# A change to a kernel

A Trainium2 kernel in raw Bass. Each change is traced through the code before it is run; then its result is given, and at the end why.

## The reference

~~~python
import numpy as np
import jax
import jax.numpy as jnp
def _softmax(x, axis=-1):
    return jax.nn.softmax(x, axis=axis)
def _gelu(x):
    return jax.nn.gelu(x, approximate=True)
def _silu(x):
    return jax.nn.silu(x)
def _sigmoid(x):
    return jax.nn.sigmoid(x)
def _layernorm(x, axis=-1, eps=1e-05):
    m = jnp.mean(x, axis=axis, keepdims=True)
    v = jnp.var(x, axis=axis, keepdims=True)
    return (x - m) / jnp.sqrt(v + eps)
def _scatter_add(tgt, idx, src, axis=0):
    return tgt.at[idx].add(src)
def _segment_sum(src, seg, n):
    return jax.ops.segment_sum(src, seg, n)
kernel_name = 'mk_macaron_d1_jaxref_r4_942f94'
def setup_inputs(seed: int=0):
    np.random.seed(seed)
    _w = jnp.asarray
    def _L0_attn_setup():
        import jax, jax.numpy as jnp
        import numpy as np
        D = 256
        M = 16
        H = D // M
        EPS = 1e-05
        def _rmsnorm(x, w, eps=EPS):
            var = jnp.mean(jnp.square(x), axis=-1, keepdims=True)
            return x * jax.lax.rsqrt(var + eps) * w
        key = jax.random.key(seed)
        ks = jax.random.split(key, 5)
        B, T = (4, 256)
        x = jax.random.normal(ks[0], (B, T, D), dtype=jnp.float32)
        norm_w = jnp.ones((D,), dtype=jnp.float32)
        s = 1.0 / np.sqrt(D)
        W_v = jax.random.uniform(ks[1], (D, D), dtype=jnp.float32, minval=-s, maxval=s)
        W_a = jax.random.uniform(ks[2], (H * M * (M + 1), D), dtype=jnp.float32, minval=-s, maxval=s)
        W_out = jax.random.uniform(ks[3], (D, D), dtype=jnp.float32, minval=-s, maxval=s)
        return {'x': x, 'norm_w': norm_w, 'W_v': W_v, 'W_a': W_a, 'W_out': W_out}
    _L0_attn_in = _L0_attn_setup()
    def _L0_ffn_setup():
        import jax, jax.numpy as jnp
        import numpy as np
        D, H, E, K, S = (256, 512, 8, 2, 1)
        B, L = (4, 512)
        key = jax.random.key(seed)
        ks = jax.random.split(key, 9)
        std = 0.02
        return {'x': jax.random.normal(ks[0], (B, L, D), dtype=jnp.float32), 'router_w': jax.random.normal(ks[1], (E, D), dtype=jnp.float32) * std, 'experts_bias': jnp.zeros((E,), dtype=jnp.float32), 'w1': jax.random.normal(ks[2], (E, D, H), dtype=jnp.float32) * std, 'w3': jax.random.normal(ks[3], (E, D, H), dtype=jnp.float32) * std, 'w2': jax.random.normal(ks[4], (E, H, D), dtype=jnp.float32) * std, 'sw1': jax.random.normal(ks[5], (S, D, H), dtype=jnp.float32) * std, 'sw3': jax.random.normal(ks[6], (S, D, H), dtype=jnp.float32) * std, 'sw2': jax.random.normal(ks[7], (S, H, D), dtype=jnp.float32) * std}
    _L0_ffn_in = _L0_ffn_setup()
    _d = {'L0_attn_x': _L0_attn_in['x'], 'L0_attn_norm_w': _L0_attn_in['norm_w'], 'L0_attn_W_v': _L0_attn_in['W_v'], 'L0_attn_W_a': _L0_attn_in['W_a'], 'L0_attn_W_out': _L0_attn_in['W_out'], 'L0_ffn_router_w': _L0_ffn_in['router_w'], 'L0_ffn_experts_bias': _L0_ffn_in['experts_bias'], 'L0_ffn_w1': _L0_ffn_in['w1'], 'L0_ffn_w3': _L0_ffn_in['w3'], 'L0_ffn_w2': _L0_ffn_in['w2'], 'L0_ffn_sw1': _L0_ffn_in['sw1'], 'L0_ffn_sw3': _L0_ffn_in['sw3'], 'L0_ffn_sw2': _L0_ffn_in['sw2']}
    _x0 = _d['L0_attn_x']
    _d['L0_attn_x'] = jax.random.normal(jax.random.fold_in(jax.random.key(seed), 1), (8, 512, 256), dtype=_x0.dtype)
    del _x0
    return _d
def reference(L0_attn_x, L0_attn_norm_w, L0_attn_W_v, L0_attn_W_a, L0_attn_W_out, L0_ffn_router_w, L0_ffn_experts_bias, L0_ffn_w1, L0_ffn_w3, L0_ffn_w2, L0_ffn_sw1, L0_ffn_sw3, L0_ffn_sw2):
    def _L0_attn_ref(x, norm_w, W_v, W_a, W_out):
        import jax, jax.numpy as jnp
        import numpy as np
        D = 256
        M = 16
        H = D // M
        EPS = 1e-05
        def _rmsnorm(x, w, eps=EPS):
            var = jnp.mean(jnp.square(x), axis=-1, keepdims=True)
            return x * jax.lax.rsqrt(var + eps) * w
        B, T, _ = x.shape
        h = _rmsnorm(x, norm_w)
        v = (h @ W_v.T).reshape(B, T, H, M)
        gate_logits = (h @ W_a.T).reshape(B, T, H, M, M + 1)
        gates = jax.nn.softmax(gate_logits, axis=-1)
        a0 = gates[..., 0]
        A = gates[..., 1:]
        A_t = jnp.moveaxis(A, 1, 0)
        u_t = jnp.moveaxis(a0 * v, 1, 0)
        def step(state, inp):
            At, ut = inp
            new = jnp.einsum('bhij,bhj->bhi', At, state) + ut
            return (new, new)
        init = jnp.zeros((B, H, M), dtype=x.dtype)
        _, ys = jax.lax.scan(step, init, (A_t, u_t))
        h_out = jnp.moveaxis(ys, 0, 1).reshape(B, T, D)
        return x + h_out @ W_out.T
    def _L0_ffn_ref(x, router_w, experts_bias, w1, w3, w2, sw1, sw3, sw2):
        import jax, jax.numpy as jnp
        import numpy as np
        D, H, E, K, S = (256, 512, 8, 2, 1)
        B, L = (4, 512)
        b, l, d = x.shape
        xf = x.reshape(-1, d)
        sg = jnp.einsum('td,sdh->tsh', xf, sw1)
        su = jnp.einsum('td,sdh->tsh', xf, sw3)
        shared_out = jnp.einsum('tsh,shd->td', jax.nn.silu(sg) * su, sw2)
        logits = xf @ router_w.T + experts_bias
        rw, sel = jax.lax.top_k(logits, K)
        rw = jax.nn.softmax(rw.astype(jnp.float32), axis=-1).astype(x.dtype)
        cw = (jax.nn.one_hot(sel, E, dtype=x.dtype) * rw[..., None]).sum(axis=1)
        g = jnp.einsum('td,edh->teh', xf, w1)
        u = jnp.einsum('td,edh->teh', xf, w3)
        eo = jax.nn.silu(g) * u
        moe_out = jnp.einsum('te,teh,ehd->td', cw, eo, w2)
        return (moe_out + shared_out).reshape(b, l, d)
    x = L0_attn_x
    x = x + 0.5 * _L0_ffn_ref(_layernorm(x, axis=-1), L0_ffn_router_w, L0_ffn_experts_bias, L0_ffn_w1, L0_ffn_w3, L0_ffn_w2, L0_ffn_sw1, L0_ffn_sw3, L0_ffn_sw2)
    x = x + _L0_attn_ref(_layernorm(x, axis=-1), L0_attn_norm_w, L0_attn_W_v, L0_attn_W_a, L0_attn_W_out)
    x = x + 0.5 * _L0_ffn_ref(_layernorm(x, axis=-1), L0_ffn_router_w, L0_ffn_experts_bias, L0_ffn_w1, L0_ffn_w3, L0_ffn_w2, L0_ffn_sw1, L0_ffn_sw3, L0_ffn_sw2)
    return x
_drawn_inputs = setup_inputs
def setup_inputs(seed=0):
    import zlib
    import numpy as np
    out = dict(_drawn_inputs(seed))
    spreads = {'L0_attn_norm_w': (1.0, 0.6), 'L0_ffn_experts_bias': (0.0, 0.8)}
    factors = {'L0_attn_W_v': 3.719,
     'L0_attn_W_a': 7.025,
     'L0_attn_W_out': 3.529,
     'L0_ffn_router_w': 5.204,
     'L0_ffn_w1': 4.477,
     'L0_ffn_w3': 4.433,
     'L0_ffn_w2': 4.428,
     'L0_ffn_sw1': 3.185,
     'L0_ffn_sw3': 3.133,
     'L0_ffn_sw2': 3.151}
    for name, (base, spread) in spreads.items():
        noise = np.random.default_rng([zlib.crc32(name.encode()), seed]).standard_normal(out[name].shape)
        drawn = base * np.exp(spread * noise) if base else spread * noise
        out[name] = jnp.asarray(drawn.astype(out[name].dtype))
    for name, factor in factors.items():
        out[name] = (out[name] * factor).astype(out[name].dtype)
    return out
~~~

## The kernel

This version passes the check below. Parts that the changes do not touch are left out, as marked.

~~~python
from contextlib import ExitStack
import concourse.bass as bass
from concourse import mybir
F32 = mybir.dt.float32
F16 = mybir.dt.float16
I32 = mybir.dt.int32
U32 = mybir.dt.uint32
ALU = mybir.AluOpType
ACT = mybir.ActivationFunctionType
AX = mybir.AxisListType
P = 128
BATCH, TIME, D = 8, 512, 256
STEPS = P // BATCH
TILES = TIME // STEPS
KD = D // P
HID = 512
HC = HID // P
NE = 8
ITEM = 256
SHARED = BATCH * TIME // ITEM
SPARSE = 2 * BATCH * TIME // ITEM + NE - 1
HEADS, M = 16, 16
GATE = M * (M + 1)
ROW = GATE + M
WS = 64.0
AS = 4.0
EPS = 1e-5
WEXP = 2 * (2 * KD * HID + HC * D)
O1H, O1L = 0, KD * HID
# ... lines 30 to 43 stand in the diff
        w = base + o_hi
        last = dve.scalar_tensor_tensor(out=g.wf[:, w + PART:w + 2 * PART], in0=raw[:, n * PART:(n + 1) * PART],
                                        scalar=WS, in1=g.wf[:, w:w + PART], op0=ALU.mult, op1=ALU.subtract)
    return last
# ... lines 48 to 56 left out
def load_inputs(nc, g, a):
    with ExitStack() as ctx:
        sem = lambda n: ctx.enter_context(nc.semaphore(n))
        x_in, small_in, iotas, tri, ident_z, consts, shared_in, shared_hi = map(sem, (
            "x_in", "small_in", "iotas", "tri", "ident_z", "consts", "shared_in", "shared_hi"))
        block = ctx.enter_context(nc.Block())
        @block.sync
        def _(sp):
# ... lines 65 to 72 left out
            sp.wait_ge(x_in, 16 * BATCH)
        @block.gpsimd
        def _(pool):
# ... lines 76 to 78 left out
                                   a["router_w"][:, k * P:(k + 1) * P].rearrange("e p -> p e")).then_inc(small_in, 16)
                pool.dma_start(g.nw, a["norm_w"].rearrange("(k p) -> p k", p=P)).then_inc(small_in, 16)
            pool.dma_start(g.bias, a["bias"].partition_broadcast(P)).then_inc(small_in, 16)
# ... lines 82 to 98 stand in the diff
            act.activation(g.rw[:, 0], g.rw_raw, ACT.Copy, scale=WS).then_inc(consts, 1)
            act.wait_ge(shared_in, 48)
            split_weights_high(act, g, NE * WEXP, staged(g, NE), ALL_PARTS).then_inc(shared_hi, 1)
        @block.vector
        def _(dve):
# ... lines 104 to 113 stand in the diff
def tile_statistics(g, dve, t, stat):
    dve.bn_stats(g.stats[:, bass.ds(t * 6, 6)], g.x2[:, bass.ds(t * D, D)]).then_inc(stat, 1)
def mean_and_variance(g, dve, stat):
    dve.wait_ge(stat, TILES)
    for t in range(TILES):
        last = dve.bn_aggr(g.mv3[:, t], g.stats[:, t * 6:(t + 1) * 6])
    last.then_inc(stat, 1)
    dve.wait_ge(stat, TILES + 1)
def refined_rsqrt(dve, out, root, value, eps, tmp, then):
    then(dve.reciprocal(out, root))
    then(dve.tensor_tensor(tmp, out, out, ALU.mult))
    then(dve.scalar_tensor_tensor(out=tmp, in0=value, scalar=eps, in1=tmp, op0=ALU.add, op1=ALU.mult))
    then(dve.tensor_scalar(tmp, tmp, -0.5, 1.5, ALU.mult, ALU.add))
# ... lines 127 to 132 stand in the diff
        w = g.work
        rows = [w[:, r * 512:(r + 1) * 512] for r in range(2)]
# ... lines 135 to 137 left out
        yst = [g.late[:, 8192 + r * 512:8704 + r * 512] for r in range(2)]
        gat = [g.late[:, r * D:(r + 1) * D] for r in range(GATHERS)]
        spare = [[w, 0, 1024], [g.late, 8192, 9472], [w, 3072, 4096]]
        def temp(n):
            for s in spare:
                if s[1] + n <= s[2]:
                    s[1] += n
                    return s[0][:, s[1] - n:s[1]]
            raise ValueError("no room")
# ... lines 147 to 149 left out
        member = temp(128).bitcast(F16)
        cum, slot_of, prod = temp(256), temp(256), temp(256)
# ... lines 152 to 158 stand in the diff
        gp, up_, yp = (g.psum[:, 0:2], g.psum[:, 2:4], g.psum[:, 4:6])
        tp, rp = g.psum[:, 6], g.psum[:, 7]
        tbank = [b.bitcast(F16).rearrange("p (l k t) -> p l k t", l=2, k=KD) for b in (tp, g.psum[:, 4])]
        router_ps = rp[:, 0:256]
# ... lines 163 to 177 stand in the diff
            stored = sem("stored")
# ... lines 179 to 198 stand in the diff
            def transposes(src, bank, done):
                for l in range(2):
                    for k in range(KD):
                        for s in range(2):
                            last = pe.transpose(bank[:, l, k, s * P:(s + 1) * P], src((s * 2 + l) * D + k * P), g.ident16)
                last.then_inc(done, 1)
            def token_rows(n):
# ... lines 206 to 211 left out
            def router(n, par):
                pe.wait_ge(r_xt, n + 1)
                for s in range(2):
                    col = n * 2 * NE + s * NE
                    i = 0
                    for k in range(KD):
                        for lx, lw in ((0, 0), (0, 1), (1, 0)):
                            last = pe.matmul(router_ps[:, bass.ds(col, NE)], xt[par][:, lx, k, s * P:(s + 1) * P],
# ... lines 220 to 230 left out
            router(SHARED - 1, 1)
            def ranks():
# ... lines 233 to 244 stand in the diff
                m = 2 * gi + h
                if h == 0:
                    pe.wait_ge(xt_ok, gi + 1)
                if not (isinstance(gi, int) and gi == 0):
                    pe.wait_ge(hid_ok, m - 1)
                for ps, o_hi, o_lo in ((gp, O1H, O1L), (up_, O3H, O3L)):
                    for c in range(2):
                        i = 0
                        for k in range(KD):
                            for lx, o in ((0, o_hi), (0, o_lo), (1, o_hi)):
                                off = o + k * HID + (2 * h + c) * P
                                last = pe.matmul(ps[:, h, c * ITEM:(c + 1) * ITEM], g.wf[:, bass.ds(wbase + off, P)],
# ... lines 257 to 259 left out
            def down(gi, par, h, wbase):
                m = 2 * gi + h
                pe.wait_ge(h_lo, m + 1)
                i = 0
                for c in range(2):
                    for lh, o in ((0, O2H), (0, O2L), (1, O2H)):
                        for s in range(2):
                            off = o + (2 * h + c) * D
                            last = pe.matmul(yp[:, par, s * D:(s + 1) * D],
                                             hb[2 * par + h][:, lh, c, s * P:(s + 1) * P],
                                             g.wf[:, bass.ds(wbase + off, D)],
                                             start=(h == 0 and i == 0), stop=(h == 1 and c == 1 and lh == 1),
                                             skip_group_check=True)
                            i += 1
                last.then_inc(dn_done, 1)
            def item(gi, par, wu, wd, rows_next, y_free):
                up(gi, par, 0, wu)
                rows_next()
                if wd is not None:
                    y_free()
                    down(gi - 1, 1 - par, 0, wd)
                up(gi, par, 1, wu)
                if wd is not None:
                    down(gi - 1, 1 - par, 1, wd)
            ws = NE * WEXP
            nothing = lambda: None
            shared_rows(0, 0)
            item(0, 0, ws, None, lambda: shared_rows(1, 1), nothing)
# ... lines 288 to 299 stand in the diff
            def expert(par):
                return pe.snap(reg[par], min_val=0, max_val=NE - 1) * WEXP
            pe.wait_ge(slots_ok, 1)
            if first:
                pe.wait_ge(split_lo, len(in_turn))
            else:
                pe.wait_ge(w_back, 16)
# ... lines 307 to 313 stand in the diff
                    load_expert(n + 1, 1 - par)
                item(gi, par, cur, before, ahead, lambda: pe.wait_ge(y_sh, gi - 2))
# ... lines 316 to 332 stand in the diff
                load_expert(n + 1, 0)
# ... lines 334 to 347 stand in the diff
            act.activation(g.std, g.mv3[:, :, 1], ACT.Sqrt, bias=g.eps, scale=1.0).then_inc(std, 1)
            def router(n, par):
# ... lines 350 to 352 left out
                act.activation(xt[par].rearrange("p l k t -> p (l k t)"), tbank[par].rearrange("p l k t -> p (l k t)"),
                               ACT.Copy).then_inc(r_xt, 1)
# ... lines 355 to 363 left out
            with act.Fori(1, SHARED // 2 - 1) as q:
                router(2 * q, 0)
                row_high(2 * q + 2, 0)
                router(2 * q + 1, 1)
# ... lines 368 to 376 stand in the diff
                    act.wait_ge(g.raw_in[u[1]], 48)
# ... lines 378 to 387 stand in the diff
                    act.wait_ge(up_done, last_up)
                act.activation(xt[par].rearrange("p l k t -> p (l k t)"), tbank[0].rearrange("p l k t -> p (l k t)"),
                               ACT.Copy).then_inc(xt_ok, 1)
            def half(gi, par, h):
                m = 2 * gi + h
                act.wait_ge(up_done, m + 1)
                if not (isinstance(gi, int) and gi == 0):
                    act.wait_ge(h_lo, m - 1)
                act.activation(hid[h], gp[:, h], ACT.Tanh, scale=0.5 / WS).then_inc(tanh_ok, 1)
# ... lines 397 to 402 left out
            def item(gi, par, nxt, y_copy):
                half(gi, par, 0)
                if nxt:
                    x_high(gi + 1, 1 - par, None if isinstance(gi, int) and gi == 0 else 2 * gi)
                hid_high(gi, par, 0)
                half(gi, par, 1)
                hid_high(gi, par, 1)
                y_copy()
            def y_stage(gi, par, n, first):
                act.wait_ge(dn_done, 2 * gi + 2)
                if not first:
                    act.wait_ge(y_out[par], first_free(n))
                act.activation(yst[par], yp[:, par], ACT.Copy).then_inc(y_sp, 1)
            def first_free(nh):
# ... lines 417 to 448 stand in the diff
                with dve.Fori(0, TILES // 8) as q:
                    for n in range(8):
                        tile_statistics(g, dve, 8 * q + n, stat)
                mean_and_variance(g, dve, stat)
            dve.engine_nop().then_inc(var_ok, 1)
            chain = [0]
            def then(ins):
                ins.then_inc(rt, 1)
                chain[0] += 1
                dve.wait_ge(rt, chain[0])
            dve.wait_ge(std, 1)
            refined_rsqrt(dve, g.rstd, g.std, g.mv3[:, :, 1], EPS, g.ms, then)
            def normalise(n, par):
                for s in range(2):
                    t = 2 * n + s
                    last = dve.tensor_scalar(hid[par][:, s * D:(s + 1) * D], g.x2[:, bass.ds(t * D, D)],
# ... lines 465 to 518 left out
            def slots():
# ... lines 520 to 528 left out
            def tiles():
                passed3 = passed.rearrange("p (n e) -> p n e", e=NE)
                then(dve.tensor_tensor(passed3, g.iota[:, NE + SHARED:].unsqueeze(2).broadcast_to((P, SPARSE, NE)),
# ... lines 532 to 542 stand in the diff
                dve.scalar_tensor_tensor(out=hid[h], in0=hid[h], scalar=1.0, in1=gp[:, h], op0=ALU.add, op1=ALU.mult).then_inc(s_ok, 1)
                dve.wait_ge(s_ok, m + 1)
                dve.scalar_tensor_tensor(out=hid[h], in0=hid[h], scalar=AS / (2 * WS * WS), in1=up_[:, h],
                                         op0=ALU.mult, op1=ALU.mult).then_inc(hid_ok, 1)
            def hid_low(gi, par, h):
                m = 2 * gi + h
                dve.wait_ge(h_hi, m + 1)
                dve.tensor_tensor(hb[2 * par + h][:, 1].rearrange("p c t -> p (c t)"), hid[h],
                                  hb[2 * par + h][:, 0].rearrange("p c t -> p (c t)"), ALU.subtract).then_inc(h_lo, 1)
            def add_y(gi, n, par):
                dve.wait_ge(dn_done, 2 * gi + 2)
                xs = g.x2[:, bass.ds(n * 2 * D, 2 * D)]
                dve.scalar_tensor_tensor(out=xs, in0=yp[:, par], scalar=0.5 / (WS * AS), in1=xs,
                                         op0=ALU.mult, op1=ALU.add).then_inc(y_sh, 1)
            def item(gi, par, add, extra=(None, None)):
                half(gi, par, 0)
                hid_low(gi, par, 0)
                if extra[0]:
                    extra[0]()
                half(gi, par, 1)
                hid_low(gi, par, 1)
                if add is not None:
                    add_y(gi - 1, add, 1 - par)
                if extra[1]:
                    extra[1]()
            item(0, 0, None, (best_logits, best_experts))
# ... lines 569 to 633 stand in the diff
                for k in range(2):
                    n = 2 * t + k
                    r = n % GATHERS
                    if n >= GATHERS:
                        pool.wait_ge(added, n - GATHERS + 1)
                    pool.indirect_dma_start(gat[r], None, g.outs,
                                            bass.IndirectOffsetOnAxis(ap=g.slot[:, k * TILES + t:k * TILES + t + 1], axis=0)
# ... lines 641 to 648 stand in the diff
                    load_weight(sp, a, KEPT - 1 - n // 3, n % 3, piece[n % 2], piece_in[n % 2])
# ... lines 650 to 681 stand in the diff
                                     g.x[b * STEPS:(b + 1) * STEPS, r * per_round:(r + 1) * per_round]).then_inc(stored, 16)
                sp.wait_ge(stored, 16 * BATCH * (TILES // per_round))
# ... lines 684 to 688 left out
def attention(nc, g, a):
    with ExitStack() as ctx:
        def sem(n):
            return ctx.enter_context(nc.semaphore(f"att_{n}"))
        w = g.work
        at = [0]
# ... lines 695 to 713 left out
        raw = [over[:, r * 512:(r + 1) * 512] for r in range(4)]
        late = g.late.bitcast(F16)
# ... lines 716 to 728 left out
        raw_in = [sem(f"raw_in{r}") for r in range(4)]
# ... lines 730 to 737 left out
        y_out, y_in = sem("y_out"), sem("y_in")
# ... lines 739 to 977 left out
            def then(ins):
                ins.then_inc(rc, 1)
                chain[0] += 1
                dve.wait_ge(rc, chain[0])
# ... lines 982 to 1085 left out
def build(nc, a, out):
    g = Core()
    with ExitStack() as ctx:
        def sb(name, shape, dt):
            return ctx.enter_context(nc.sbuf_tensor(name, shape, dt))[:]
        g.x2 = sb("x_tokens", [P, TILES * D], F32)
        g.x = g.x2.rearrange("p (n d) -> p n d", d=D)
        g.wf = sb("expert_weights", [P, (NE + 1) * WEXP], F16)
        late_words = 2 * KD * HEADS * GATE // 2 + 2 * KD * D
        g.late = sb("gate_weights", [P, late_words], F32)
        g.xn = g.late[:, 0:TILES * D]
        g.xn16 = g.xn.bitcast(F16)
        g.work_words = 6144
        g.work = sb("work", [P, g.work_words], F32)
# ... lines 1100 to 1102 left out
        g.before = sb("before", [P, P], F16)
        g.rw_raw = sb("router_raw", [P, KD, NE], F32)
        g.rw = sb("router_weights", [P, 2, KD, NE], F16)
        g.nw = sb("norm_weights", [P, KD], F32)
# ... lines 1107 to 1113 stand in the diff
        g.mv3 = g.mv.rearrange("p (t c) -> p t c", c=2)
        g.std, g.rstd, g.rms, g.ms, g.hs, g.xa, g.xb, g.hb = (sb(n, [P, TILES], F32) for n in (
            "std", "rstd", "rms", "ms", "hs", "xa", "xb", "hb"))
        g.cw = sb("expert_shares", [P, 2 * TILES], F32)
        g.slot = sb("slots_of_tokens", [P, 2 * TILES], U32)
# ... lines 1119 to 1131 stand in the diff
        ffn(nc, g, "f1", a, None)
        attention(nc, g, a)
# ... lines 1134 to 1152 left out
~~~

## The check

Each version is built for the chip and then run in the instruction-level simulator with its race detector on. The run must end, and the outputs must be finite and agree with the reference within bounds. A version can fail by a data race, a semaphore race, a deadlock, NaN or inf, wrong values, a read of memory that it has not written, or a refusal by the build. The simulator fills memory that was never written with NaN and refuses most reads of bytes that still belong to an earlier tile.

## Change 1, to the kernel above

~~~diff
--- before.py
+++ after.py
@@ -30,14 +30,29 @@
 O3H, O3L = 2 * KD * HID, 3 * KD * HID
 O2H, O2L = 4 * KD * HID, 4 * KD * HID + HC * D
 KEPT = 2
-EARLY = 12
-GATHERS = 16
+GATHERS = 12
+ROUND = 8
+SLOT_TILES = SPARSE * ITEM // P
+PAIRS = 2 * TILES
+CHUNK = 16
 PART = KD * HID
 class Core:
     pass
 def split_weights_high(act, g, base, raw, parts):
     for n, o_hi in enumerate(parts):
         last = act.activation(g.wf[:, base + o_hi:base + o_hi + PART], raw[:, n * PART:(n + 1) * PART], ACT.Copy, scale=WS)
+    return last
+def scale_weights(act, raw, parts):
+    n = len(parts) * PART
+    return act.activation(raw[:, 0:n], raw[:, 0:n], ACT.Copy, scale=WS)
+def split_scaled(act, pool, g, base, raw, parts, high):
+    for n, o_hi in enumerate(parts):
+        w = base + o_hi
+        if high:
+            last = act.activation(g.wf[:, w:w + PART], raw[:, n * PART:(n + 1) * PART], ACT.Copy)
+        else:
+            last = pool.tensor_tensor(g.wf[:, w + PART:w + 2 * PART], raw[:, n * PART:(n + 1) * PART],
+                                      g.wf[:, w:w + PART], ALU.subtract)
     return last
 def split_weights_low(dve, g, base, raw, parts):
     for n, o_hi in enumerate(parts):
@@ -82,17 +97,20 @@
             pool.memset(g.ident, 0.0).then_inc(ident_z, 1)
             pool.memset(g.ones, 1.0).then_inc(ident_z, 1)
             pool.memset(g.before, 1.0).then_inc(ident_z, 1)
-            pool.memset(g.zeros, 0.0).then_inc(tri, 1)
             pool.memset(g.eps, EPS).then_inc(tri, 1)
             pool.iota(g.iota_i[:, 0:NE], pattern=[[1, NE]], base=0, channel_multiplier=0).then_inc(iotas, 1)
             pool.iota(g.iota_i[:, NE:NE + SHARED], pattern=[[ITEM, SHARED]], base=0, channel_multiplier=0).then_inc(iotas, 1)
-            pool.iota(g.iota_i[:, NE + SHARED:], pattern=[[1, SPARSE]], base=0, channel_multiplier=0).then_inc(iotas, 1)
+            c = NE + SHARED + SPARSE
+            pool.iota(g.iota_i[:, NE + SHARED:c], pattern=[[1, SPARSE]], base=0, channel_multiplier=0).then_inc(iotas, 1)
+            pool.iota(g.iota_i[:, c:c + TILES], pattern=[[P, TILES]], base=-BATCH * TIME // 2,
+                      channel_multiplier=1).then_inc(iotas, 1)
+            pool.iota(g.iota_i[:, c + TILES:c + TILES + P], pattern=[[1, P]], base=0, channel_multiplier=0).then_inc(iotas, 1)
             pool.wait_ge(ident_z, 3)
             pool.affine_select(out=g.ident, in_=g.ident, compare_op=ALU.not_equal, fill=1.0, base=0,
                                pattern=[[-1, P]], channel_multiplier=1).then_inc(tri, 1)
             pool.affine_select(out=g.before, in_=g.before, compare_op=ALU.is_gt, fill=0.0, base=0,
                                pattern=[[1, P]], channel_multiplier=-1).then_inc(tri, 1)
-            pool.wait_ge(tri, 4)
+            pool.wait_ge(tri, 3)
         @block.scalar
         def _(act):
             act.wait_ge(small_in, 16 * (KD + 2))
@@ -104,10 +122,13 @@
             dve.wait_ge(consts, 1)
             dve.scalar_tensor_tensor(out=g.rw[:, 1], in0=g.rw_raw, scalar=WS, in1=g.rw[:, 0],
                                      op0=ALU.mult, op1=ALU.subtract)
-            dve.wait_ge(iotas, 3)
-            dve.tensor_copy(g.iota, g.iota_i)
+            dve.wait_ge(iotas, 5)
+            c = NE + SHARED + SPARSE
+            dve.tensor_copy(g.iota, g.iota_i[:, 0:c])
+            dve.tensor_copy(g.token, g.iota_i[:, c:c + TILES])
+            dve.tensor_copy(g.lanes, g.iota_i[:, c + TILES:c + TILES + P])
             dve.tensor_scalar(g.nws, g.nw, WS, None, ALU.mult)
-            dve.wait_ge(tri, 4)
+            dve.wait_ge(tri, 3)
             dve.tensor_copy(g.ident16, g.ident)
             dve.wait_ge(shared_hi, 1)
             split_weights_low(dve, g, NE * WEXP, staged(g, NE), ALL_PARTS)
@@ -127,6 +148,7 @@
     then(dve.tensor_tensor(out, out, tmp, ALU.mult))
 def ffn(nc, g, tag, a, out):
     first, final = a is not None, out is not None
+    early = 12 if first else 8
     with ExitStack() as ctx:
         def sem(n):
             return ctx.enter_context(nc.semaphore(f"{tag}_{n}"))
@@ -152,7 +174,11 @@
         fills = temp(NE * SHARED)
         ntile, tend, count = temp(NE), temp(NE), temp(NE)
         passed = temp(SPARSE * NE)
-        slot_f, ediff = temp(64), temp(32)
+        ediff = temp(32)
+        slot_f, slot_a, slot_b = (g.late[:, 9472 + n * PAIRS:9472 + (n + 1) * PAIRS] for n in range(3))
+        lane_hot = [v.bitcast(F16).rearrange("p (c l) -> p c l", l=P) for v in (w[:, 0:1024], w[:, 3072:4096])]
+        tile_hot = [g.late[:, 8192 + r * 640:8192 + r * 640 + CHUNK * SLOT_TILES // 2].bitcast(F16).rearrange(
+            "p (c a) -> p c a", a=SLOT_TILES) for r in range(2)]
         logit3, best3, besti3 = (v.rearrange("p (t e) -> p t e", e=NE) for v in (logit, best, besti))
         chosen3 = chosen.rearrange("p (k t) -> p k t", k=2)
         cum3 = cum.rearrange("p (e t) -> p e t", e=NE)
@@ -163,15 +189,14 @@
         def xn_part(n, l):
             return g.xn16[:, bass.ds(n * 4 * D, 4 * D)].rearrange("p (s l d) -> p s l d", s=2, l=2)[:, :, l]
         (stat, var_ok, std, r_rows, r_t, r_xt, r_hi, r_lo, r_mm, rt, diff_ok, e_ok, member_ok, rank_ok, slots_ok,
-         scattered, t_done, xt_ok, up_done, tanh_ok, s_ok, hid_ok, h_hi, h_lo, dn_done, y_sh, y_sp,
+         lanes_ok, tiles_ok, inv_ok, tok_ok, xn_saved, t_done, xt_ok, up_done, tanh_ok, s_ok, hid_ok, h_hi, h_lo, dn_done, y_sh, y_sp,
          added) = map(sem, (
              "stat", "var_ok", "std", "r_rows", "r_t", "r_xt", "r_hi", "r_lo", "r_mm", "rt", "diff_ok", "e_ok",
-             "member_ok", "rank_ok", "slots_ok", "scattered", "t_done", "xt_ok", "up_done",
+             "member_ok", "rank_ok", "slots_ok", "lanes_ok", "tiles_ok", "inv_ok", "tok_ok", "xn_saved", "t_done", "xt_ok", "up_done",
              "tanh_ok", "s_ok", "hid_ok", "h_hi", "h_lo", "dn_done", "y_sh", "y_sp", "added"))
         if first:
-            zeroed, w_saved, split_hi, split_lo, new_stat = map(sem, (
-                "zeroed", "w_saved", "split_hi", "split_lo", "new_stat"))
-            piece_in = [sem("piece_in0"), sem("piece_in1")]
+            w_saved, scaled, split_hi, split_lo, new_stat = map(sem, ("w_saved", "scaled", "split_hi", "split_lo", "new_stat"))
+            piece_in = [g.raw_in[NE - 1], g.raw_in[NE - 2]]
         else:
             w_back = sem("w_back")
         if final:
@@ -179,20 +204,27 @@
         rows_sp = [sem("rows_sp0"), sem("rows_sp1")]
         y_out = [sem("y_out0"), sem("y_out1")]
         gat_in = g.gat_in
-        gathers_before = 0 if first else 2 * TILES // GATHERS
+        def gathers_with(r):
+            return len(range(r, PAIRS, GATHERS))
         piece = [w[:, 0:PART], g.late[:, 8192:8192 + PART]]
         n_whole, n_pieces = NE - KEPT, 3 * KEPT
-        units = {item: [] for item in range(EARLY)}
+        units = {item: [] for item in range(SHARED)}
         for n in range(n_whole):
-            units[3 + n].append(("expert", NE - 1 - n))
+            units[(0, 0, 1, 1, 2, 3)[n]].append(("expert", NE - 1 - n))
         for n in range(n_pieces):
-            units[EARLY - 5 + n if n < 2 else EARLY - 4 + n // 2].append(("piece", n))
-        in_turn = [u for item in range(EARLY) for u in units[item]]
+            units[7 + n // 2].append(("piece", n))
+        in_turn = [u for item in range(SHARED) for u in units[item]]
         def unit(u):
             kind, n = u
             if kind == "expert":
                 return in_turn.index(u), n * WEXP, staged(g, n), ALL_PARTS
             return in_turn.index(u), (KEPT - 1 - n // 3) * WEXP, piece[n % 2], ALL_PARTS[n % 3:n % 3 + 1]
+        slot_f_all = g.late[:, 9472:9472 + SLOT_TILES]
+        def tile_one_hot(eng, c, n):
+            j = c * CHUNK + n
+            t = j % TILES
+            return eng.tensor_scalar(tile_hot[c % 2][:, n], g.lanes[:, 0:SLOT_TILES], slot_a[:, j:j + 1],
+                                     g.token[:, t:t + 1], ALU.is_equal, ALU.mult)
         block = ctx.enter_context(nc.Block())
         @block.tensor
         def _(pe):
@@ -233,12 +265,20 @@
                 pe.wait_ge(member_ok, 1)
                 pe.matmul(rp[:, 0:256], g.before, member, start=True, stop=True)
                 pe.matmul(rp[:, 256:512], g.ones, member, start=True, stop=True).then_inc(rank_ok, 1)
+            def tokens_of_slots(c):
+                pe.wait_ge(lanes_ok, c + 1)
+                pe.wait_ge(tiles_ok, c + 1)
+                for n in range(CHUNK):
+                    last = pe.matmul(rp[:, 0:SLOT_TILES], lane_hot[c % 2][:, n], tile_hot[c % 2][:, n],
+                                     start=(c == 0 and n == 0), stop=((c + 1) * CHUNK == PAIRS and n == CHUNK - 1),
+                                     skip_group_check=True)
+                last.then_inc(inv_ok, 1)
             def shared_rows(gi, n):
                 if not (isinstance(gi, int) and gi == 0):
                     pe.wait_ge(xt_ok, gi)
                 transposes(token_rows(n), tbank[0], t_done)
             def sparse_rows(gi, half, par):
-                pe.wait_ge(rows_sp[par], 16 * (half - EARLY // 2) + 16)
+                pe.wait_ge(rows_sp[par], 32 * (half - early // 2) + 32)
                 pe.wait_ge(xt_ok, gi)
                 transposes(lambda c: rows[par].bitcast(F16)[:, c:c + P], tbank[0], t_done)
             def up(gi, par, h, wbase):
@@ -288,12 +328,18 @@
             item(1, 1, ws, ws, lambda: shared_rows(2, 2), nothing)
             ranks()
             item(2, 0, ws, ws, lambda: shared_rows(3, 3), nothing)
-            with pe.Fori(0, (EARLY - 4) // 2) as q:
-                m, n = 2 * q + 3, 2 * q + 4
-                item(m, 1, ws, ws, lambda: shared_rows(m + 1, m + 1), lambda: pe.wait_ge(y_sh, m - 2))
-                item(n, 0, ws, ws, lambda: shared_rows(n + 1, n + 1), lambda: pe.wait_ge(y_sh, n - 2))
-            gi = EARLY - 1
-            item(gi, 1, ws, ws, lambda: sparse_rows(EARLY, EARLY // 2, 0), lambda: pe.wait_ge(y_sh, gi - 2))
+            for n in range(3, 7):
+                item(n, n % 2, ws, ws, lambda: shared_rows(n + 1, n + 1), lambda: pe.wait_ge(y_sh, n - 2))
+                if n >= 5:
+                    tokens_of_slots(2 * (n - 5))
+                    tokens_of_slots(2 * (n - 5) + 1)
+            if early > 8:
+                with pe.Fori(0, (early - 8) // 2) as q:
+                    m, n = 2 * q + 7, 2 * q + 8
+                    item(m, 1, ws, ws, lambda: shared_rows(m + 1, m + 1), lambda: pe.wait_ge(y_sh, m - 2))
+                    item(n, 0, ws, ws, lambda: shared_rows(n + 1, n + 1), lambda: pe.wait_ge(y_sh, n - 2))
+            gi = early - 1
+            item(gi, 1, ws, ws, lambda: sparse_rows(early, early // 2, 0), lambda: pe.wait_ge(y_sh, gi - 2))
             reg = [pe.alloc_register(f"{tag}_expert{r}") for r in range(2)]
             def load_expert(n, par):
                 pe.reg_load(reg[par], g.texp[0:1, bass.ds(n, 1)])
@@ -307,7 +353,7 @@
             load_expert(0, 0)
             before = ws
             for n in range(3):
-                gi, par = EARLY + n, n % 2
+                gi, par = early + n, n % 2
                 cur = expert(par)
                 def ahead():
                     sparse_rows(gi + 1, (gi + 1) // 2, 1 - par)
@@ -316,17 +362,17 @@
                 before = cur
             with pe.Fori(0, (SPARSE - 5) // 2) as q:
                 n = 2 * q + 3
-                gi = EARLY + n
+                gi = early + n
                 before, cur = expert(0), expert(1)
                 def ahead_of_even():
-                    sparse_rows(gi + 1, q + EARLY // 2 + 2, 0)
+                    sparse_rows(gi + 1, q + early // 2 + 2, 0)
                     load_expert(n + 1, 0)
                 def ahead_of_odd():
-                    sparse_rows(gi + 2, q + EARLY // 2 + 2, 1)
+                    sparse_rows(gi + 2, q + early // 2 + 2, 1)
                     load_expert(n + 2, 1)
                 item(gi, 1, cur, before, ahead_of_even, lambda: pe.wait_ge(y_sp, n - 2))
                 item(gi + 1, 0, expert(0), cur, ahead_of_odd, lambda: pe.wait_ge(y_sp, n - 1))
-            n, gi = SPARSE - 2, EARLY + SPARSE - 2
+            n, gi = SPARSE - 2, early + SPARSE - 2
             before, cur = expert(0), expert(1)
             def ahead_of_last():
                 sparse_rows(gi + 1, (gi + 1) // 2, 0)
@@ -334,14 +380,18 @@
             item(gi, 1, cur, before, ahead_of_last, lambda: pe.wait_ge(y_sp, n - 2))
             last_e = expert(0)
             g0 = gi + 2
-            item(gi + 1, 0, last_e, cur, lambda: shared_rows(g0, EARLY), lambda: pe.wait_ge(y_sp, n - 1))
-            item(g0, 1, ws, last_e, lambda: shared_rows(g0 + 1, EARLY + 1), lambda: pe.wait_ge(y_sp, n))
-            item(g0 + 1, 0, ws, ws, lambda: shared_rows(g0 + 2, EARLY + 2), lambda: pe.wait_ge(y_sp, n + 1))
-            item(g0 + 2, 1, ws, ws, lambda: shared_rows(g0 + 3, EARLY + 3), lambda: pe.wait_ge(y_sp, n + 2))
-            item(g0 + 3, 0, ws, ws, nothing, lambda: pe.wait_ge(y_sh, EARLY + 1))
-            pe.wait_ge(y_sh, EARLY + 2)
-            down(g0 + 3, 0, 0, ws)
-            down(g0 + 3, 0, 1, ws)
+            item(gi + 1, 0, last_e, cur, lambda: shared_rows(g0, early), lambda: pe.wait_ge(y_sp, n - 1))
+            item(g0, 1, ws, last_e, lambda: shared_rows(g0 + 1, early + 1), lambda: pe.wait_ge(y_sp, n))
+            item(g0 + 1, 0, ws, ws, lambda: shared_rows(g0 + 2, early + 2), lambda: pe.wait_ge(y_sp, n + 1))
+            item(g0 + 2, 1, ws, ws, lambda: shared_rows(g0 + 3, early + 3), lambda: pe.wait_ge(y_sp, n + 2))
+            for m in range(3, SHARED - early - 1):
+                item(g0 + m, 1 - m % 2, ws, ws, lambda: shared_rows(g0 + m + 1, early + m + 1),
+                     lambda: pe.wait_ge(y_sh, early + m - 2))
+            m = SHARED - early - 1
+            item(g0 + m, 0, ws, ws, nothing, lambda: pe.wait_ge(y_sh, early + m - 2))
+            pe.wait_ge(y_sh, early + m - 1)
+            down(g0 + m, 0, 0, ws)
+            down(g0 + m, 0, 1, ws)
         @block.scalar
         def _(act):
             act.wait_ge(var_ok, 1)
@@ -368,9 +418,6 @@
                 row_high(2 * q + 3, 1)
             router(SHARED - 2, 0)
             router(SHARED - 1, 1)
-            if first:
-                act.dma_start(g.slots.rearrange("(n p) d -> p n d", p=P),
-                              g.zeros.unsqueeze(1).broadcast_to((P, SPARSE * ITEM // P, D))).then_inc(zeroed, 16)
             def split(u):
                 n, base, raw, parts = unit(u)
                 if u[0] == "expert":
@@ -378,10 +425,12 @@
                     if u[1] + 2 < NE:
                         act.wait_ge(split_lo, in_turn.index(("expert", u[1] + 2)) + 1)
                 else:
-                    act.wait_ge(piece_in[u[1] % 2], 16 * (u[1] // 2 + 1))
+                    act.wait_ge(piece_in[u[1] % 2], 48 + 16 * (u[1] // 2 + 1))
                     if u[1] % 3 == 0:
                         act.wait_ge(split_lo, in_turn.index(("expert", KEPT - 1 - u[1] // 3 + 2)) + 1)
-                split_weights_high(act, g, base, raw, parts).then_inc(split_hi, 1)
+                scale_weights(act, raw, parts).then_inc(scaled, 1)
+                act.wait_ge(scaled, n + 1)
+                split_scaled(act, None, g, base, raw, parts, True).then_inc(split_hi, 1)
             def x_high(gi, par, last_up):
                 act.wait_ge(t_done, gi + 1)
                 if last_up is not None:
@@ -417,32 +466,33 @@
                 return 16 * nh
             nothing = lambda: None
             x_high(0, 0, None)
-            item(0, 0, True, nothing)
-            item(1, 1, True, nothing)
+            for n in range(2):
+                item(n, n, True, nothing)
+                for u in units[n] if first else []:
+                    split(u)
             act.wait_ge(diff_ok, 1)
             act.activation(ediff, ediff, ACT.Exp).then_inc(e_ok, 1)
             if first:
-                for n in range(2, EARLY):
+                for n in range(2, early):
                     item(n, n % 2, True, nothing)
                     for u in units[n]:
                         split(u)
             else:
-                with act.Fori(1, EARLY // 2) as q:
+                with act.Fori(1, early // 2) as q:
                     item(2 * q, 0, True, nothing)
                     item(2 * q + 1, 1, True, nothing)
-            gi = EARLY
+            gi = early
             item(gi, 0, True, nothing)
             item(gi + 1, 1, True, lambda: y_stage(gi, 0, 0, True))
             item(gi + 2, 0, True, lambda: y_stage(gi + 1, 1, 0, True))
             with act.Fori(0, (SPARSE - 3) // 2) as q:
-                b = EARLY + 2 * q + 3
+                b = early + 2 * q + 3
                 item(b, 1, True, lambda: y_stage(b - 1, 0, q + 1, False))
                 item(b + 1, 0, True, lambda: y_stage(b, 1, q + 1, False))
-            gi = EARLY + SPARSE
+            gi = early + SPARSE
             item(gi, 1, True, lambda: y_stage(gi - 1, 0, SPARSE // 2, False))
-            item(gi + 1, 0, True, nothing)
-            item(gi + 2, 1, True, nothing)
-            item(gi + 3, 0, False, nothing)
+            for m in range(1, SHARED - early):
+                item(gi + m, 1 - m % 2, m < SHARED - early - 1, nothing)
         @block.vector
         def _(dve):
             if first:
@@ -532,11 +582,26 @@
                                        tend.unsqueeze(1).broadcast_to((P, SPARSE, NE)), ALU.is_ge))
                 then(dve.tensor_reduce(prod[:, 0:SPARSE], passed3, AX.X, ALU.add))
                 then(dve.tensor_scalar(g.texp, prod[:, 0:SPARSE], NE - 1.0, None, ALU.min))
+            def places():
+                then(dve.tensor_scalar(slot_a, slot_f, 1.0 / P, 0.5 - 0.5 / P, ALU.mult, ALU.subtract))
+                then(dve.tensor_scalar(slot_a, slot_a, 8388608.0, None, ALU.add))
+                then(dve.tensor_scalar(slot_a, slot_a, 8388608.0, None, ALU.subtract))
+                then(dve.scalar_tensor_tensor(out=slot_b, in0=slot_a, scalar=-float(P), in1=slot_f, op0=ALU.mult, op1=ALU.add))
                 dve.engine_nop().then_inc(slots_ok, 1)
-            def split(u):
-                n, base, raw, parts = unit(u)
-                dve.wait_ge(split_hi, n + 1)
-                split_weights_low(dve, g, base, raw, parts).then_inc(split_lo, 1)
+            def one_hots(c):
+                if c >= 2:
+                    dve.wait_ge(inv_ok, c - 1)
+                for n in range(CHUNK):
+                    j = c * CHUNK + n
+                    last = dve.tensor_scalar(lane_hot[c % 2][:, n], g.lanes, slot_b[:, j:j + 1], None, ALU.is_equal)
+                    if n % 2 == 0:
+                        last = tile_one_hot(dve, c, n)
+                last.then_inc(lanes_ok, 1)
+            def decode():
+                dve.wait_ge(inv_ok, PAIRS // CHUNK)
+                then(dve.tensor_scalar(slot_f_all, rp[:, 0:SLOT_TILES], BATCH * TIME / 2.0, None, ALU.add))
+                then(dve.tensor_copy(g.tok, slot_f_all))
+                dve.engine_nop().then_inc(tok_ok, 1)
             def half(gi, par, h):
                 m = 2 * gi + h
                 dve.wait_ge(tanh_ok, m + 1)
@@ -569,65 +634,75 @@
             item(1, 1, 0, (members, None))
             item(2, 0, 1, (shares, counts))
             item(3, 1, 2, (slots, tiles))
-            if first:
-                for n in range(3, EARLY):
-                    if n > 3:
-                        item(n, n % 2, n - 1)
-                    for u in units[n]:
-                        split(u)
-            else:
-                with dve.Fori(2, EARLY // 2) as q:
+            places()
+            item(4, 0, 3, (lambda: one_hots(0), lambda: one_hots(1)))
+            item(5, 1, 4, (None, lambda: one_hots(2)))
+            item(6, 0, 5, (lambda: one_hots(3), decode))
+            item(7, 1, 6)
+            if early > 8:
+                with dve.Fori(4, early // 2) as q:
                     item(2 * q, 0, 2 * q - 1)
                     item(2 * q + 1, 1, 2 * q)
-            item(EARLY, 0, EARLY - 1)
+            item(early, 0, early - 1)
             with dve.Fori(0, (SPARSE - 1) // 2) as q:
-                b = EARLY + 2 * q + 1
+                b = early + 2 * q + 1
                 item(b, 1, None)
                 item(b + 1, 0, None)
-            def combine(t, r, k, cnt):
-                dve.wait_ge(gat_in[r], cnt)
-                xs = g.x2[:, bass.ds(t * D, D)]
-                if k == 1:
-                    dve.wait_ge(added, 2 * t + 1)
-                dve.scalar_tensor_tensor(out=xs, in0=gat[r], scalar=g.cw[:, bass.ds(t + k * TILES, 1)], in1=xs,
-                                         op0=ALU.mult, op1=ALU.add).then_inc(added, 1)
-            def combine_tiles(t, rounds, n0, n1):
-                for n in range(n0, n1):
-                    for k in range(2):
-                        combine(t + n, 2 * n + k, k, 16 * rounds + 16 * gathers_before + 16)
-                    if first:
-                        dve.wait_ge(added, 2 * (t + n) + 2)
-                        tile_statistics(g, dve, t + n, new_stat)
-            b, per_round = EARLY + SPARSE, GATHERS // 2
+            def combine(t):
+                for k in range(2):
+                    n = 2 * t + k
+                    r = n % GATHERS
+                    earlier = n // GATHERS + (0 if first else gathers_with(r))
+                    dve.wait_ge(gat_in[r], 16 * earlier + 16)
+                    xs = g.x2[:, t * D:(t + 1) * D]
+                    if k == 1:
+                        dve.wait_ge(added, n)
+                    dve.scalar_tensor_tensor(out=xs, in0=gat[r], scalar=g.cw[:, t + k * TILES:t + k * TILES + 1], in1=xs,
+                                             op0=ALU.mult, op1=ALU.add).then_inc(added, 1)
+                if first:
+                    dve.wait_ge(added, 2 * t + 2)
+                    tile_statistics(g, dve, t, new_stat)
+            b, per_item = early + SPARSE, 3 if first else 4
             item(b, 1, None)
-            item(b + 1, 0, EARLY)
-            item(b + 2, 1, EARLY + 1)
-            combine_tiles(0, 0, 0, per_round // 2)
-            item(b + 3, 0, EARLY + 2)
-            combine_tiles(0, 0, per_round // 2, per_round)
-            add_y(b + 3, EARLY + 3, 0)
-            with dve.Fori(1, TILES // per_round) as q:
-                combine_tiles(q * per_round, q, 0, per_round)
+            for m in range(1, SHARED - early):
+                item(b + m, 1 - m % 2, early + m - 1)
+                for t in range(per_item * (m - 1), per_item * m):
+                    combine(t)
+            add_y(b + SHARED - early - 1, SHARED - 1, 0)
+            for t in range(per_item * (SHARED - early - 1), TILES):
+                combine(t)
             if first:
                 mean_and_variance(g, dve, new_stat)
         @block.gpsimd
         def _(pool):
+            def split(u):
+                n, base, raw, parts = unit(u)
+                pool.wait_ge(split_hi, n + 1)
+                split_scaled(None, pool, g, base, raw, parts, False).then_inc(split_lo, 1)
+            before_slots = n_whole
+            if first:
+                for u in in_turn[:before_slots]:
+                    split(u)
             pool.wait_ge(slots_ok, 1)
+            for c in range(PAIRS // CHUNK):
+                if c >= 2:
+                    pool.wait_ge(inv_ok, c - 1)
+                for n in range(1, CHUNK, 2):
+                    last = tile_one_hot(pool, c, n)
+                last.then_inc(tiles_ok, 1)
             if first:
-                pool.wait_ge(zeroed, 16)
-            for t in range(TILES):
-                for k in range(2):
-                    pool.indirect_dma_start(g.slots, bass.IndirectOffsetOnAxis(ap=g.slot[:, k * TILES + t:k * TILES + t + 1], axis=0),
-                                            g.xn[:, t * D:(t + 1) * D], None).then_inc(scattered, 16)
-            def store(n, par):
-                first = pool.snap(n * ITEM)
-                pool.wait_ge(y_sp, n + 1)
-                pool.dma_start(g.outs[bass.ds(first, ITEM)].rearrange("(s p) d -> p s d", p=P),
-                               yst[par].rearrange("p (s d) -> p s d", s=2)).then_inc(y_out[par], 16)
-            with pool.Fori(0, SPARSE // 2) as q:
-                store(2 * q, 0)
-                store(2 * q + 1, 1)
-            store(SPARSE - 1, 0)
+                for u in in_turn[before_slots:]:
+                    split(u)
+                pool.wait_ge(split_lo, len(in_turn))
+            pool.wait_ge(tok_ok, 1)
+            pool.wait_ge(xn_saved, 16)
+            for n in range(SPARSE):
+                if n >= 2:
+                    pool.wait_ge(t_done, early + n - 1)
+                for s in range(2):
+                    c = 2 * n + s
+                    pool.indirect_dma_start(rows[n % 2][:, s * D:(s + 1) * D], None, g.xn_dram,
+                                            bass.IndirectOffsetOnAxis(ap=g.tok[:, c:c + 1], axis=0)).then_inc(rows_sp[n % 2], 16)
             pool.wait_ge(y_out[0], 16 * (SPARSE // 2 + 1))
             pool.wait_ge(y_out[1], 16 * (SPARSE // 2))
             for t in range(TILES):
@@ -641,8 +716,11 @@
                                             ).then_inc(gat_in[r], 16)
         @block.sync
         def _(sp):
+            sp.wait_ge(r_lo, SHARED)
+            sp.dma_start(g.xn_dram.rearrange("(t p) d -> p t d", p=P),
+                         g.xn.rearrange("p (t d) -> p t d", d=D)).then_inc(xn_saved, 16)
             if first:
-                sp.wait_ge(slots_ok, 1)
+                sp.wait_ge(inv_ok, PAIRS // CHUNK)
                 for n in range(n_pieces):
                     if n >= 2:
                         sp.wait_ge(split_lo, in_turn.index(("piece", n - 2)) + 1)
@@ -650,32 +728,29 @@
                 sp.wait_ge(split_lo, len(in_turn))
             else:
                 sp.dma_start(g.wf[:, KEPT * WEXP:NE * WEXP], g.w_dram).then_inc(w_back, 16)
-            sp.wait_ge(scattered, 16 * 2 * TILES)
-            def load(n, par, gi):
+            def store(n, par):
                 start = sp.snap(n * ITEM)
-                if not (isinstance(n, int) and n < 2):
-                    sp.wait_ge(t_done, gi - 1)
-                sp.dma_start(rows[par].rearrange("p (s d) -> p s d", s=2),
-                             g.slots[bass.ds(start, ITEM)].rearrange("(s p) d -> p s d", p=P)).then_inc(rows_sp[par], 16)
-            load(0, 0, EARLY)
-            load(1, 1, EARLY + 1)
+                sp.wait_ge(y_sp, n + 1)
+                sp.dma_start(g.outs[bass.ds(start, ITEM)].rearrange("(s p) d -> p s d", p=P),
+                             yst[par].rearrange("p (s d) -> p s d", s=2)).then_inc(y_out[par], 16)
             loops = (SPARSE - 3) // 2
             with sp.Fori(0, loops) as q:
-                n = 2 * q
-                load(n + 2, 0, EARLY + n + 2)
-                load(n + 3, 1, EARLY + n + 3)
+                store(2 * q, 0)
+                store(2 * q + 1, 1)
                 if first:
                     bit = (NE - KEPT) * WEXP // loops
                     sp.dma_start(g.w_dram[:, bass.ds(q * bit, bit)],
                                  g.wf[:, bass.ds(q * bit + KEPT * WEXP, bit)]).then_inc(w_saved, 16)
-            load(SPARSE - 1, 0, EARLY + SPARSE - 1)
+            store(SPARSE - 3, 0)
+            store(SPARSE - 2, 1)
+            store(SPARSE - 1, 0)
             if first:
                 sp.wait_ge(w_saved, 16 * loops)
             if final:
                 sp.wait_ge(y_sh, SHARED)
-                per_round = GATHERS // 2
+                per_round = ROUND
                 for r in range(TILES // per_round):
-                    sp.wait_ge(added, GATHERS * (r + 1))
+                    sp.wait_ge(added, 2 * per_round * (r + 1))
                     for b in range(BATCH):
                         t0 = r * per_round * STEPS
                         sp.dma_start(out[b, t0:t0 + per_round * STEPS].rearrange("(n t) d -> t n d", t=STEPS),
@@ -1107,7 +1182,10 @@
         g.nws = sb("scaled_norm_weights", [P, KD], F32)
         g.bias = sb("router_bias", [P, NE], F32)
         g.eps = sb("eps", [P, 1], F32)
-        g.iota_i = g.work[:, 1024:1024 + NE + SHARED + SPARSE].bitcast(I32)
+        g.iota_i = g.work[:, 1024:1024 + NE + SHARED + SPARSE + TILES + P].bitcast(I32)
+        g.token = sb("token_numbers", [P, TILES], F32)
+        g.lanes = sb("lanes", [P, P], F16)
+        g.tok = sb("tokens_of_slots", [P, SLOT_TILES], U32)
         g.iota = sb("iota", [P, NE + SHARED + SPARSE], F32)
         g.stats = sb("stats", [P, TILES * 6], F32)
         g.mv = sb("mean_var", [P, TILES * 2], F32)
@@ -1119,13 +1197,12 @@
         g.texp = sb("experts_of_tiles", [P, SPARSE], I32)
         g.psum = ctx.enter_context(nc.psum_tensor("psum", [P, 8, 512], F32))[:]
         rows = SPARSE * ITEM
-        g.slots = nc.dram_tensor("slot_rows", (rows, D), F32, kind="Internal").ap()
+        g.xn_dram = nc.dram_tensor("token_rows", (BATCH * TIME, D), F32, kind="Internal").ap()
         g.outs = nc.dram_tensor("slot_outputs", (rows, D), F32, kind="Internal").ap()
         g.w_dram = nc.dram_tensor("split_weights", (P, (NE - KEPT) * WEXP), F16, kind="Internal").ap()
         gd = [nc.dram_tensor(f"gates{r}", (P, HEADS * ROW), F32, kind="Internal").ap() for r in range(2)]
         g.g_dram = gd
         g.y_dram = nc.dram_tensor("head_outputs", (P, STEPS * M), F32, kind="Internal").ap()
-        g.zeros = g.late[:, late_words - D:late_words]
         g.raw_in = {e: ctx.enter_context(nc.semaphore(f"raw_in{e}")) for e in range(KEPT, NE)}
         g.gat_in = [ctx.enter_context(nc.semaphore(f"gat_in{r}")) for r in range(GATHERS)]
         load_inputs(nc, g, a)
~~~

### Trace

1. Hunks in order.
   - Constants: `EARLY` goes, `GATHERS` 16→12, `SLOT_TILES`=78, `PAIRS`=64, `CHUNK`=16. Weight splits move from DVE to pool, with an in-place scale on ACT.
   - Load: five iotas, `tri` target 4→3, new `g.token` and `g.lanes`.
   - `ffn` names: `early` is 12 or 8. `slot_f`, `slot_a`, `slot_b` sit at late 9472 + 64n. `lane_hot` covers work 0:1024 and 3072:4096. `tile_hot` sits at late 8192 + 640r. Semaphores `lanes_ok`, `tiles_ok`, `inv_ok`, `tok_ok`, `xn_saved`, `scaled` are new. `piece_in` reuses `raw_in[7]` and `raw_in[6]`.
   - PE: `tokens_of_slots` into `rp[:, 0:78]`, and new item loops.
   - ACT: the zero store goes, splits start at item 0.
   - DVE: `places`, `one_hots`, `decode`, and an unrolled combine.
   - Pool: splits, odd tile one-hots, row gathers from `xn_dram`. SP: saves xn, loads pieces, stores outputs.
   - Build: `g.token`, `g.lanes`, `g.tok`, `xn_dram`; `zeros` goes.

2. Load counts. `tri` gets eps, ident and before = 3, matching both `wait_ge(tri, 3)`. `iotas` gets 5, matching. `iota_i` spans 8+16+39+32+128 = 223 words from work 1024. `g.token` holds 128t + p − 2048, from −2048 to 2047, and every such integer is exact in fp16. Closed.

3. Space in bytes per partition. x 32768, wf 110592, late 9728×4 = 38912, work 24576: together 206848. Printed and evident small tensors come to about 4.4 KiB, and the new ones are 128+256+312 = 696. The limit is about 212,800, leaving roughly 800. Some declarations are left out, so the exact total cannot be formed, but nothing printed exceeds it.

4. Overlays. `tile_hot` covers late 8192:8816 and 8832:9456, below `slot_f` at 9472, and `slot_b` ends at 9664 < 9728. Does the one-hot writing destroy live routing temps? The `tiles` and `places` operations pass through `then`, and `slots_ok` follows them; pool writes only after `pool.wait_ge(slots_ok, 1)`. `member` was read by `ranks()`, before the later routing stages. `slot_f_all` is 78 columns and covers 14 of `slot_a`, but it is written after `inv_ok` reaches 4, when every one-hot has been consumed. Closed.

5. Chunk handshake. `one_hots(0)` and `one_hots(1)` run at DVE item 4 and need no `inv_ok`. PE finishes item 5 and then waits `lanes_ok` 1 and 2. DVE's `one_hots(2)` waits `inv_ok` 1 at the end of item 5, when PE has already supplied item 5 and down 4. `one_hots(3)` waits `inv_ok` 2 in item 6, after PE chunks 0 and 1, and PE issues item 6 before chunks 2 and 3. `decode` waits `inv_ok` 4, which PE supplies before item 7. Pool first needs the first six splits, whose ACT halves fall in items 0,0,1,1,2,3. No cycle.

6. PSUM accumulation. The first matmul of c=0 starts, and the other 63 accumulate in `rp[:, 0:78]`. The Trainium skill (PSUM page) says a start clears a bank's written bits over the quadrants it writes, not its data. No other group uses `rp` between chunks: router and ranks are over, and transposes use `tbank[0]`, bank 6. DVE's read waits for count 4. Closed.

7. Pieces. `piece[0]` is work 0:1024, shared with `lane_hot[0]` and both `rows`. SP loads after `inv_ok` 4, and pool gathers rows only after `pool.wait_ge(split_lo, len(in_turn))`. The `raw_in[7]` wait at 48 precedes reuse: ACT split, pool split, tile one-hots, `inv_ok`, then SP's load. `piece_in` targets 64, 80, 96 match three loads each. Closed.

8. Row gathers. Slot s = 128a + l becomes partition l, column a; item n reads columns 2n and 2n+1 into the halves of `rows[n % 2]`. Each item adds 32, matching `32 * (half - early // 2) + 32`. Reuse at n=2 waits `t_done` early+1, meaning item early has been transposed. For n=38 it waits early+37, after item early+36. `xn_saved` covers the DRAM write. An unfilled slot decodes as 0+2048, a valid row in the 4096-row tensor. Closed.

9. Combine. `gathers_with(r)` is 6 for r<4 and 5 otherwise, so the second pass's `gat_in` bases match 64 gathers over 12 slots. The gathers cover late 0:3072, tiles 0 to 11, while the late shared items begin at tile 16. `early + SPARSE` shared tails total 4 or 8 items. Closed.

10. `places()` must produce a = floor(slot/128). The lines are `tensor_scalar(slot_a, slot_f, 1.0 / P, 0.5 - 0.5 / P, ALU.mult, ALU.subtract)`, then add 8388608.0, then subtract it, each stored as F32. The Trainium skill (VectorE page) gives the compute as fp32.
    - Slot 300 (a=2, l=44): 2.34375 − 0.49609375 = 1.84765625. Above 2^23 the spacing is 1, so it rounds to 2. Then `slot_b` = 300 − 256 = 44. Right.
    - Slot 9983 (a=77, l=127): 77.49609375 rounds to 77. Right.
    - Slot 128: 0.50390625 rounds to 1. Right.
    - Slot 0: −0.49609375 + 8388608 = 8388607.50390625. Does this round to 8388608? Below 2^23 the fp32 spacing is 0.5, so the nearest value is 8388607.5. The subtraction then gives −0.5, not 0.

11. Extent of that error. For a=0, a result of 0 needs l/128 − 0.49609375 ≥ −0.25. l=31 gives −0.25390625 and ends at −0.5; l=32 gives −0.24609375 and ends at 0. So slots 0 to 31 all get `slot_a` = −0.5. Then `slot_b` = 64 + l, but `g.lanes[:, 0:SLOT_TILES]` holds 0 to 77, so `ALU.is_equal` against −0.5 is never true. Their tile one-hots are all zero and they add nothing to `rp`.

12. Consequence. Column 0, lanes 0 to 31 of `rp` receive 0, and `decode` turns that into token 2048. The first sparse item therefore computes expert outputs for token 2048 in 32 rows. The final gather still uses `g.slot`, from which the previous version scattered correctly, so the pairs assigned slots 0 to 31 read token 2048's output weighted by their own `g.cw`. The index is legal and the data finite: no NaN and no bounds fault.

13. Are slots 0 to 31 occupied? The lines of `slots()` are left out. Rows were addressed directly by `g.slot` in a tensor of 39×256 rows, and `g.before` is a strict prefix matrix, fitting zero-based ranks. With 8192 pairs over 8 experts the first tile is almost surely occupied. Both FFN calls repeat the error, and the attention scan between them carries the first one to later time steps. The scaled expert weights make a sparse output of order one, so the wrong rows are not rounding noise.

14. Weighing. The handshakes, overlays and counters close on the printed lines. The remaining fault is arithmetic and independent of schedule: rounding by 2^23 with a negative argument can leave a half, and does so here for l up to 31, so the slot inversion loses the first 32 slots. The forecast is finite, wrong values; the residual doubt is the unseen slot numbering, the omitted lines and the check's bound.

Verdict before the run: it gives wrong values (chance of passing: 10 in 100).

### Result

The version gave wrong values.

~~~text
output 0 (8, 512, 256): relative error 1.097e-01 (under 2e-2 is asked for); farthest at (4, 10, 199): 10.28504753112793 for -3.8581371307373047
~~~

## Trying a fix

Steps 10 to 12 found this fault. The error 1.097e-01 fits the 32 lost slots; the farthest value, 10.28504753112793 for -3.8581371307373047, lies in the first token tile, where low slots likely fall. Rounding needs a constant whose spacing stays 1 below it: 12582912.0.

~~~diff
--- before.py
+++ after.py
@@ -585,6 +585,6 @@
             def places():
                 then(dve.tensor_scalar(slot_a, slot_f, 1.0 / P, 0.5 - 0.5 / P, ALU.mult, ALU.subtract))
-                then(dve.tensor_scalar(slot_a, slot_a, 8388608.0, None, ALU.add))
-                then(dve.tensor_scalar(slot_a, slot_a, 8388608.0, None, ALU.subtract))
+                then(dve.tensor_scalar(slot_a, slot_a, 12582912.0, None, ALU.add))
+                then(dve.tensor_scalar(slot_a, slot_a, 12582912.0, None, ALU.subtract))
                 then(dve.scalar_tensor_tensor(out=slot_b, in0=slot_a, scalar=-float(P), in1=slot_f, op0=ALU.mult, op1=ALU.add))
                 dve.engine_nop().then_inc(slots_ok, 1)
~~~

12582912 is 1.5 times 2^23, so sums on both sides of it have fp32 spacing 1. Slots 0 to 31 now give `slot_a` 0 and `slot_b` l; slot 9983 still gives 77 and 127, and no argument is a tie. No instruction, count or space changes. The risk left is a second wrong-value fault that the first hid, perhaps resting on the left-out lines of `slots()`; the size of the error makes that unlikely. Chance of passing: 90 in 100.

The patched version passed the check.

The run confirms the cause and the patch; the patched version was not run on a chip. The two edits were tested together, as they have to be, since the same constant is added and taken off. The patch cures the fault: it adds no wait or instruction and gives up no part of the change. Clamping `slot_a` at 0 before `slot_b` is formed would also serve, at one more operation. The try's placing of low slots rests on left-out lines, and it says "likely".

## Why change 1 failed

The deciding rule is fp32 rounding: spacing is 0.5 in the binade just below 2^23 and 1 in the binade above it, so the old constant is sure to give whole numbers only for sums at or above it; a smaller sum can end on a half. The code gives the F32 tiles and the constant, and the VectorE page the fp32 compute. A chip would be harmed too, by the same rule. The earlier kernel scattered rows straight through `g.slot`, without this rounding.

The trace in hindsight. The forecast was right. Steps 10 and 11 decided it, and their boundary between l=31 (−0.25390625) and l=32 (−0.24609375) holds.

Step 13 rested on the left-out lines of `slots()` for zero-based slot numbers, and on an estimate for the size of the error. The failing run's 1.097e-01 bears out the size, and the passing run, in which the constant alone changed, shows that lost slots were in use; the exact numbering stays inferred. Step 3's space total stayed open because declarations are left out; the version built, so it fits. The patched version keeps the handshakes and overlays of steps 4 to 9 and passes in the simulator.

To carry over. When a change takes a floor in fp32 by adding and subtracting a large constant, test the smallest argument, negative ones included: 2^23 has spacing 0.5 just below it, while 1.5·2^23 has spacing 1 on both sides.
